# A change to a kernel

A Trainium2 kernel in Tile. Each change is traced through the code before it is run; then its result is given, and at the end why.

## The inputs

From the reference program:

~~~python
kernel_name = 'mk_conv_attn_hybrid_d4_conv_nchw96_3f3673'
~~~

The reference program's inputs, by name, type and shape:

~~~text
x: float32 [4, 96, 64, 64]
L0_conv_Win: float32 [192, 96]
L0_conv_conv_w: float32 [192, 1, 3, 3]
L0_conv_conv_b: float32 [192]
L0_conv_sel_w: float32 [4, 38, 192]
L0_conv_dt_w: float32 [4, 192, 6]
L0_conv_dt_b: float32 [4, 192]
L0_conv_A_logs: float32 [768, 16]
L0_conv_Ds: float32 [768]
L0_conv_ln_g: float32 [192]
L0_conv_ln_b: float32 [192]
L0_conv_Wout: float32 [96, 192]
L1_conv_w1: float32 [576, 96]
L1_conv_g1: float32 [576]
L1_conv_b1: float32 [576]
L1_conv_m1: float32 [576]
L1_conv_v1: float32 [576]
L1_conv_wd: float32 [576, 1, 3, 3]
L1_conv_gd: float32 [576]
L1_conv_bd: float32 [576]
L1_conv_md: float32 [576]
L1_conv_vd: float32 [576]
L1_conv_w2: float32 [96, 576]
L1_conv_g2: float32 [96]
L1_conv_b2: float32 [96]
L1_conv_m2: float32 [96]
L1_conv_v2: float32 [96]
L2_attn_w1: float32 [192, 96]
L2_attn_bn1_gamma: float32 [192]
L2_attn_bn1_beta: float32 [192]
L2_attn_bn1_mean: float32 [192]
L2_attn_bn1_var: float32 [192]
L2_attn_r: float32 [192, 192]
L2_attn_i: float32 [192, 192]
L2_attn_rb: float32 [192]
L2_attn_ib: float32 [192]
L2_attn_w2: float32 [96, 192]
L2_attn_bn2_gamma: float32 [96]
L2_attn_bn2_beta: float32 [96]
L2_attn_bn2_mean: float32 [96]
L2_attn_bn2_var: float32 [96]
L2_ffn_W1: float32 [384, 96]
L2_ffn_b1: float32 [384]
L2_ffn_W2: float32 [96, 384]
L2_ffn_b2: float32 [96]
L3_attn_Wqkv: float32 [96, 288]
L3_attn_bqkv: float32 [288]
L3_attn_Wff: float32 [96, 96]
L3_attn_bff: float32 [96]
L3_ffn_W1: float32 [384, 96]
L3_ffn_b1: float32 [384]
L3_ffn_W2: float32 [96, 384]
L3_ffn_b2: float32 [96]
~~~

## The kernel

This version passes the check below. Parts that the changes do not touch are left out, as marked.

~~~python
# ... lines 1 to 4 stand in the diff
from concourse import mybir
from concourse._compat import with_exitstack
F32 = mybir.dt.float32
F16 = mybir.dt.float16
F8 = mybir.dt.float8e5
AF = mybir.ActivationFunctionType
ALU = mybir.AluOpType
AX = mybir.AxisListType
PSUM = bass.MemoryType.PSUM
B, C, H, W = 4, 96, 64, 64
L = H * W
K, NS, R, DI = 4, 16, 6, 192
# ... lines 17 to 19 left out
CH = 512
NCH = L // CH
RPC = CH // W
NTOK = L // 128
NI, NJ = DI // 32, NS // 4
ROWB = 256
KORDER = (0, 1, 3, 2)
SCAN = {"rep_d": 3, "rep_g": 3, "rep_BC": 5, "db": 3, "hc": 5}
POOL_C = (1, 3, 6, 8, 10)
# ... lines 29 to 36 stand in the diff
COLS = [
    ("convb_a", 1), ("convb_b", 1), ("ds_a", 4), ("ds_b", 4), ("one", 1),
    ("lng_a", 1), ("lng_b", 1), ("lnb_a", 1), ("lnb_b", 1),
    ("gd", 5), ("bd", 5), ("md", 5), ("vd", 5),
    ("g2", 1), ("b2", 1), ("m2", 1), ("v2", 1),
    ("bn2_g", 1), ("bn2_b", 1), ("bn2_m", 1), ("bn2_v", 1),
    ("f2_b1", 3), ("f2_b2", 1), ("f3_b1", 3), ("f3_b2", 1), ("bff", 1),
]
PREP = [("alog", 96), ("wd", 6 * NG)]
ROWS = [
    ("convw", 9 * DI), ("g1", HID), ("b1", HID), ("m1", HID), ("v1", HID), ("g2", C), ("v2", C),
    ("bn1_g", DI), ("bn1_b", DI), ("bn1_m", DI), ("bn1_v", DI), ("bn2_g", C), ("bn2_v", C),
    ("rd", DI), ("id", DI),
]
CST = [
    ("ident", 128), ("two", 128), ("cen_a", ROWB), ("cen_b", ROWB), ("stack", 32), ("diag", 32), ("grp", C), ("mean_a", C), ("mean_b", C),
    ("cen", 128), ("mean", 128), ("r1", 128), ("r2", 128), ("mask", C),
]
def _offsets(fields):
    at, out = 0, {}
    for name, n in fields:
        out[name] = slice(at, at + n)
# ... lines 59 to 65 left out
def hybrid_kernel(ctx: ExitStack, tc: tile.TileContext, a: dict):
    pe, ac, dv = ((lambda us, banks=0, ind=False, e=e: (e, us, banks, ind)) for e in ("pe", "act", "dve"))
    wait = lambda n: ("wait", n, 0, False)
    nc = tc.nc
    mm = nc.tensor.matmul
    act = nc.scalar.activation
    load = nc.sync.dma_start
# ... lines 73 to 79 left out
    alone = []
# ... lines 81 to 83 left out
    def bank(tag="mm", turn=True):
        if alone and tag == "mm" and turn:
            tag = turns(alone)
        if tag == "mm":
            held_banks[0] += 1
        return psum.tile([128, CH], F32, name=f"ps_{tag}", tag=tag, bufs=BANKS[tag])
    held_banks, freed = [0], [0]
    def free(n=1):
        held_banks[0] -= n
# ... lines 93 to 97 left out
    def const(name, rows=slice(0, 128)):
        return cst[rows, CS[name]]
    def col(name, i=0, rows=slice(0, 128)):
        at = COL[name].start + i
# ... lines 102 to 123 left out
    def big(name):
        return bp.tile([128, 6144], F32, name=name, tag="big", bufs=2)
# ... lines 126 to 128 left out
    def tmp(name, shape=(128, CH), dtype=F32):
        if alone and dtype == F32:
            tag = turns(spare)
            if tag in SCAN:
                return pair(tag)[:, 0, : shape[1]]
        return bp.tile(list(shape), dtype, name=name, tag="tmp", bufs=TMP)
    def arrival(name):
        return bp.tile([128, CH], F32, name=name, tag="in", bufs=IN)
    def images(name, shape, zero=None, sets=2):
# ... lines 138 to 147 left out
    d_y = [images(f"y{k}_", [NCH, 256, CH]) for k in range(K)]
    d_yt = images("yt_", [NCH, DI, CH])
    d_skip = images("skip_", [NCH, DI, CH], sets=B)
    d_x1 = images("x1_", [128, H + 2, W + 2], lambda t: store(t, a["padded"]))
# ... lines 152 to 154 left out
    def split(t):
        return t.rearrange("p (a b) -> p a b", a=RPC)
# ... lines 157 to 167 left out
    skips = small.tile([128, 2, 128], F32, name="skips")
    w1 = small.tile([128, HID], F32, name="w1")
# ... lines 170 to 186 left out
    def scratch(t):
        at = 0
        def take(parts, *shape):
# ... lines 190 to 195 left out
    def first_weights():
        take = scratch(big("weights"))
# ... lines 198 to 204 left out
        nc.vector.tensor_copy(ident16, const("ident", slice(0, C))[:, :C])
# ... lines 206 to 213 left out
        nc.vector.tensor_scalar(skips[:, 0], const("ident"), ds_a, None, ALU.mult)
        nc.vector.tensor_scalar(skips[:, 1], const("two"), ds_b, None, ALU.mult)
    def later_weights():
        for t, n in ((w1, "w1_t"), (w2, "w2_t"), (wkv, "wkv"), (wq, "wq_t"), (wff, "wff"), (wa2, "wa2_t")):
            load(t, a[n])
        take = scratch(big("weights"))
# ... lines 220 to 225 left out
        yield wait(4)
# ... lines 227 to 235 left out
        for wc, lo in ((wc_a, 0), (wc_b, 128)):
# ... lines 237 to 261 left out
        take = scratch(big("weights"))
# ... lines 263 to 271 left out
        for at in (0, 1):
            load(rib[64 * at : 64 * at + 1], a["rib"][at : at + 1])
        yield wait(4)
        n = 2 * NG
        dg = take(128, n, 32)
        for part in range(3):
# ... lines 278 to 283 left out
            yield wait(1)
            store(diags[:, n * part : n * part + n, :], dg)
            yield wait(2)
# ... lines 287 to 302 left out
        for at in (0, 1):
            nc.vector.tensor_scalar(rib[64 * at : 64 * at + 1], rib[64 * at : 64 * at + 1], 64.0, None, ALU.mult)
        take = scratch(big("weights"))
        floats = []
        for n in ("f2", "f3"):
            w1f, w2f = take(128, FF), take(128, 3, C)
            load(w1f, a[f"{n}_w1_t"])
            load(w2f, a[f"{n}_w2_t"])
            floats.append((w1f, w2f))
        yield wait(3)
        for n, (w1f, w2f), (wq1, wq2, bq) in zip(("f2", "f3"), floats, ffn):
            yield dv(1.5)
# ... lines 315 to 322 left out
    def later(out, t):
        to_store.append((out, t))
    def flush():
        while to_store:
            store(*to_store.pop(0))
    def ahead(n, first, items):
        items, got = list(items), []
        for i, item in enumerate(items):
# ... lines 331 to 336 stand in the diff
        load(t, a["x"][b][:, chunk(c)])
        return t
    def arriving(b):
        return ahead(2, lambda c: fetch_image(b, c, arrival), range(NCH))
    def group_norm(b, chunks):
        st = tmp("st")[:C, : NCH * nc.vector.BN_STATS_DIM].rearrange("p (c s) -> p c s", c=NCH)
        for c, t in chunks:
            if c == 0:
                yield wait(2)
            yield dv(0.7)
            nc.vector.bn_stats(st[:, c, :], t)
        mv = bp.tile([C, 2], F32, name="gn_mv", bufs=1)
        yield dv(0.2)
        nc.vector.bn_aggr(mv, st.rearrange("p c s -> p (c s)"))
        grp = const("grp", slice(0, C))
        gm = norms_of[b] = small.tile([C, 4], F32, name=f"gn{b}")
        yield pe(0.3, 1)
        p = bank()
        mm(p[:C, 0:1], lhsT=grp, rhs=mv[:, 0:1], start=True, stop=True)
        yield dv(0.4)
        nc.vector.tensor_copy(gm[:, 0:1], p[:C, 0:1])
        free()
        nc.vector.tensor_sub(gm[:, 1:2], mv[:, 0:1], gm[:, 0:1])
        nc.vector.scalar_tensor_tensor(gm[:, 1:2], gm[:, 1:2], gm[:, 1:2], mv[:, 1:2], ALU.mult, ALU.add)
        yield pe(0.3, 1)
        p = bank()
# ... lines 363 to 368 left out
    def normalised(b, chunks, there):
        for c, t in chunks:
            if c == 0 and b > 0:
                yield wait(2)
# ... lines 373 to 376 left out
    def input_conv(b, u, c, there, done):
        while not there.issuperset(range(min(c + 3, NCH))):
            yield wait(1)
# ... lines 380 to 383 left out
        for e in (0, 1):
            for t in range(9):
                yield pe(0.9, int(t == 0), True)
                if t == 0:
                    p = bank()
                mm(p, lhsT=taps[:, t, 0:128], rhs=window(t, c + e), start=t == 0, stop=t == 8)
            yield ac(0.6)
            act(ua[:, chunk(c + e)], p, AF.Identity, bias=col("convb_a"))
            free()
        for t in range(9):
            yield pe(0.9, int(t == 0), True)
            if t == 0:
                p = bank()
            for e in (0, 1):
                mm(p[64 * e : 64 * e + 64], lhsT=taps[:, t, 128:DI], rhs=window(t, c + e), start=t == 0, stop=t == 8)
        for e in (0, 1):
            for dup in (0, 64):
                yield ac(0.6)
                act(ub[dup : dup + 64, chunk(c + e)], p[64 * e : 64 * e + 64], AF.Identity,
                    bias=col("convb_b", rows=slice(64 * e, 64 * e + 64)))
        free()
        yield ac(4.8)
        with tc.high_priority():
            cs = slice(c * CH, (c + 2) * CH)
            act(ua[:, cs], ua[:, cs], AF.Silu)
            last = act(ub[:, cs], ub[:, cs], AF.Silu)
            with tc.issue_after(last.ins) if clock[0] < 0 else nullcontext():
                nc.scalar.preload_act_table_set("natural_log_exp_and_others")
        for e in (c, c + 1):
            later(d_skip[b][e][:128], ua[:, chunk(e)])
            later(d_skip[b][e][128:], ub[:64, chunk(e)])
# ... lines 415 to 422 stand in the diff
        mm(p, lhsT=sel[:, o, 0, :], rhs=view(ua, o, c), start=True, stop=False)
        mm(p, lhsT=sel[:, o, 1, :], rhs=view(ub, o, c), start=False, stop=True)
        yield ac(0.7)
        xd = tmp("xd")
        act(xd, p, AF.Identity, bias=col("one"))
        free()
        for e in (0, 1):
            later(d_bc[o + 2 * e][i][c], xd[64 * e : 64 * e + 2 * NS])
        for part in range(3):
            yield pe(0.9, 1, part > 0)
            p = bank()
            if part < 2:
                mm(p, lhsT=dtw[:, o + 2 * part, 0:128], rhs=xd, start=True, stop=True)
                at = [(slice(0, 128), o + 2 * part, slice(0, 128))]
            else:
                for e in (0, 1):
                    mm(p[64 * e : 64 * e + 64], lhsT=dtw[:, o + 2 * e, 128:DI], rhs=xd, start=True, stop=True)
                at = [(slice(64 * e, 64 * e + 64), o + 2 * e, slice(128, DI)) for e in (0, 1)]
            yield ac(0.65)
            z = tmp("z")
            act(z, p, AF.Abs)
            yield ac(0.65)
            act(z, z, AF.Exp, scale=-1.0)
            yield ac(0.65)
            act(z, z, AF.Ln, bias=1.0)
            yield dv(0.7)
            nc.vector.scalar_tensor_tensor(p, p, 0.0, z, ALU.max, ALU.add)
            yield dv(0.85)
            g = tmp("g")
# ... lines 452 to 458 stand in the diff
                later(d_delta[k][i][c][ch], z[rows])
        traced[b].add((o, c))
    def turn(b):
        im = b % 2
        while scanned[b] < 3 * NCH:
            yield wait(1)
        parts = [big("ya"), big("yb")]
        for lo in (0, 128):
# ... lines 467 to 529 stand in the diff
    def output_norm(b, c, x, y):
        im = b % 2
        q = []
        for lo in (0, 128):
            yield pe(1.8, 1, lo > 0)
            p = bank()
            mm(p, lhsT=const("cen_a")[:, lo : lo + 128], rhs=y[0], start=True, stop=False)
            mm(p, lhsT=const("cen_b")[:, lo : lo + 128], rhs=y[1], start=False, stop=True)
            yield ac(0.7)
            s = tmp("sq")
            act(s, p, AF.Square)
            free()
            q.append(s)
        yield pe(1.8, 1)
        v = bank()
        mm(v[:C], lhsT=const("mean_a"), rhs=q[0], start=True, stop=False)
        mm(v[:C], lhsT=const("mean_b"), rhs=q[1], start=False, stop=True)
        yield ac(1.3)
        r = q[0]
        rsqrt(r[:C], v[:C])
        free()
        yield pe(1.8, 1, True)
        po = bank()
        mm(po[:C], lhsT=wc_a, rhs=y[0], start=True, stop=False)
        mm(po[:C], lhsT=wc_b, rhs=y[1], start=False, stop=True)
        yield dv(0.7)
        nc.vector.tensor_mul(po[:C], r[:C], po[:C])
        yield dv(0.75)
        nc.vector.scalar_tensor_tensor(x[:C], po[:C], wout_bias, x[:C], ALU.add, ALU.add)
        free()
# ... lines 560 to 568 stand in the diff
            ring = held["h"][:, : 8 * 8 * (W + 2)].rearrange("p (s r w) -> p s r w", s=8, r=8)
            held["wd"] = held["w"][:, : 6 * NG * 32].rearrange("p (g o x m) -> p g o x m", g=NG, o=2, x=3)
            held["ring"] = ring
            at = [(held["h"], 8 * 8 * (W + 2) + n * CH) for n in range(3)]
            at += [(held["w"], 6 * NG * 32 + 18 * (W + 2) + n * CH) for n in range(2)]
            held["spare"] = [t[:, lo : lo + CH] for t, lo in at]
# ... lines 575 to 620 stand in the diff
                po = bank()
                for q in range(NQ):
                    if q == NQ - 1:
                        yield pe(1.8)
                    mm(po[:C], lhsT=w2[:, q, :], rhs=h2[2 * q + out], start=q == 0, stop=False)
                mm(po[:C], lhsT=w2[:, NQ + out, :], rhs=h2[2 * NQ], start=False, stop=True)
                for half in (0, 1):
                    yield dv(0.6)
                    nc.vector.scalar_tensor_tensor(
                        o[half].rearrange("p (r o w) -> p r o w", o=2, w=W)[:C, :, out, :],
                        split(po[:C])[:, 4 * half : 4 * half + 4, :], t2,
# ... lines 632 to 645 stand in the diff
            for _ in range(NCH):
                while not to_norm:
# ... lines 648 to 654 stand in the diff
        mm(p, lhsT=const("cen", slice(0, x.shape[0])), rhs=x, start=True, stop=True)
        yield ac(0.7)
        r = tmp("r")
        act(r, p, AF.Square)
        yield pe(0.9, 1)
        v = bank()
        mm(v, lhsT=const("mean"), rhs=r, start=True, stop=True)
        yield ac(1.3)
        rsqrt(r, v)
        free()
        yield dv(0.85)
        if out.dtype == F8:
            nc.vector.tensor_tensor(out, r, p, ALU.mult, saturate=False)
        else:
            nc.vector.tensor_mul(out, split(r[:rows]), split(p[:rows]))
        free()
    def feed_forward(x, weights):
        wq1, wq2, bq = weights
        xq = tmp("xq", (128, CH), F8)
        yield from layer_norm(x[:C], xq)
        hq = tmp("hq", (128, 3, CH), F8)
        for m in range(3):
            yield pe(0.5, 1, m > 0)
            p = bank()
            mm(p, lhsT=wq1[:, m * 128 : (m + 1) * 128], rhs=xq, start=True, stop=True)
            yield ac(0.65)
# ... lines 681 to 684 left out
            act(acc, acc, AF.Relu, bias=bq[:, m : m + 1])
            yield ac(0.65)
            nc.scalar.activation(hq[:, m, :], acc, AF.Copy, saturate=False)
        yield pe(1.4, 1)
        p = bank()
        for m in range(3):
            mm(p[:C], lhsT=wq2[:, m, :], rhs=hq[:, m, :], start=m == 0, stop=m == 2)
        yield ac(0.65)
        acc = tmp("acc16", (128, CH), F16)
        nc.scalar.copy(acc[:C], p[:C])
        free()
        yield ac(0.65)
        act(acc[:C], acc[:C], AF.Identity, bias=bq[:C, 3:4])
        yield pe(1.4, 1)
        p = bank()
        mm(p[:C], lhsT=ident16, rhs=acc[:C], start=True, stop=False)
        mm(p[:C], lhsT=const("ident", slice(0, C))[:, :C], rhs=x[:C], start=False, stop=True)
        yield ac(0.65)
        nc.scalar.copy(x[:C], p[:C])
        free()
    def load_x(src, c):
        x = arrival("xc")
        load(x[:C], src[:C, chunk(c)])
        return x
    def spectral(b, hh):
        im = b % 2
# ... lines 711 to 787 stand in the diff
    halves_of = {}
    def layers_2_and_3(b):
        im = b % 2
        small_sums = {}
        def layer_2(c):
            x, first = load_x(d_x2[im], c), load_x(d_half[im], c)
            yield wait(3)
            yield pe(2.7, 1)
            p = bank()
            mm(p[:C], lhsT=wa2[:C, 0, :], rhs=first[:C], start=True, stop=False)
            mm(p[:C], lhsT=wa2[:, 1, :], rhs=halves_of[b][:, chunk(c)], start=False, stop=False)
            mm(p[:C], lhsT=const("ident", slice(0, C))[:, :C], rhs=x[:C], start=False, stop=True)
            yield ac(0.65)
            act(x[:C], p[:C], AF.Identity, bias=ta2)
            free()
            yield from feed_forward(x, ffn[0])
            later(d_x4[im][:C, chunk(c)], x[:C])
            yield from layer_norm(x[:C], xn_rows(c, C), C)
            kv = [tmp("kv"), tmp("kv")]
            for half, t in enumerate(kv):
                yield pe(0.9, 1, half > 0)
                p = bank()
# ... lines 810 to 818 left out
            for n in range(4):
                of = kv[n // 2][:, 2 * C * (n % 2) : 2 * C * (n % 2) + 2 * C]
# ... lines 821 to 828 left out
        def product():
            vk = small_sums["vk"]
            yield dv(0.2)
            nc.vector.tensor_mul(vk, vk, const("mask", slice(0, C)))
            yield pe(0.3, 1)
            p = bank()
            mm(p[:C, :C], lhsT=vk, rhs=wff, start=True, stop=True)
            yield dv(0.2)
            m1 = tmp("m1")[:C, :C]
            nc.vector.tensor_copy(m1, p[:C, :C])
            free()
            yield pe(0.3, 1)
            p = bank()
            mm(p[: C + 1, :C], lhsT=wq, rhs=m1, start=True, stop=True)
            yield dv(0.2)
            nc.vector.tensor_copy(m2[: C + 1], p[: C + 1, :C])
            free()
        def layer_3(c):
            x = load_x(d_x4[im], c)
            yield wait(3)
            yield pe(1.8, 1)
            p = bank()
            mm(p[:C], lhsT=m2, rhs=xn_rows(c), start=True, stop=False)
            mm(p[:C], lhsT=const("ident", slice(0, C))[:, :C], rhs=x[:C], start=False, stop=True)
            yield ac(0.65)
            act(x[:C], p[:C], AF.Identity, bias=col("bff", rows=slice(0, C)))
            free()
            yield from feed_forward(x, ffn[1])
            later(a["out"][b][:, chunk(c)], x[:C])
        return [
            Stage("spectral", 1, spectral(b, 0)),
# ... lines 860 to 866 stand in the diff
        def memory():
            u.extend([big("ua")[:, :L], big("ub")[:, :L]])
            if b > 0:
                yield from normalised(b, arriving(b), there)
                return
            chunks = [(c, fetch_image(b, c, tmp)) for c in range(NCH)]
            load(cst[:, CS["grp"]], a["cst"][:, CS["grp"]])
            load(cols, a["cols"])
            first_weights()
            yield from group_norm(b, chunks)
            yield from normalised(b, chunks, there)
        streams = [memory()]
        for c in range(0, NCH, 2):
            streams.append(input_conv(b, u, c, there, done))
# ... lines 881 to 892 stand in the diff
        out += middle(0) + layers_2_and_3(0) + front(3)
        for b in (1, 2):
            out += middle(b) + layers_2_and_3(b)
        return out
    def scans(stages):
        steps = []
        for b in range(B):
            for k in KORDER:
                for n in range(NCH):
                    steps.append({"b": b, "k": k, "c": NCH - 1 - n if k >= 2 else n, "n": n, "BC": {}, "d": {}, "g": {}})
        units = []
        for number, step in enumerate(steps):
            step["at"] = number % (K * NCH)
            u = 0
            for which, chans in enumerate(PASSES):
                for j in range(NJ):
                    for i in chans:
                        units.append({"step": step, "number": number, "u": u, "j": j, "i": i, "pass": which,
                                      "pool": u in POOL_C})
                        u += 1
        def load_states(step, j):
            t = pair("rep_BC")
            of = d_bc[step["k"]][step["b"] % 3][step["c"], 8 * j : 8 * j + 8].rearrange("(s e) l -> s (e l)", e=2)
            load(t.rearrange("p e l -> p (e l)"), of.unsqueeze(0).to_broadcast([32, 4, 2 * CH]))
            step["BC"][j] = t
        def load_channels(step, i, name):
            t = pair(f"rep_{name}")
            of = (d_delta if name == "d" else d_du)[step["k"]][step["b"] % 3][step["c"], 64 * i : 64 * i + 64]
# ... lines 921 to 929 left out
        def fetch(step, what):
            for name, i in what:
                if name == "BC":
                    load_states(step, i)
                else:
                    load_channels(step, i, name)
        both = lambda t: t.unsqueeze(1).to_broadcast([128, 2, CH])
        def inputs(x):
            x["db"] = pair("db")
            nc.gpsimd.tensor_mul(x["db"], x["step"]["g"][x["i"]], both(x["step"]["BC"][x["j"]][:, 0]))
        def decays(x, last):
            x["da"] = []
            for e in (0, 1):
                if last is not None:
                    keep(last, e)
                av = (x["step"]["k"] * NI + 2 * x["i"] + e) * NJ + x["j"]
                x["da"].append(bank("da"))
                act(x["da"][e], x["step"]["d"][x["i"]][:, e], AF.Exp, scale=aneg[:, av : av + 1])
        def states(x):
            step, u = x["step"], x["u"]
            order = slice(None, None, -1) if step["k"] >= 2 else slice(None)
            x["hc"] = pair("hc")
            x["h"] = [x["hc"][:, e] for e in (0, 1)] if x["pool"] else x["da"]
            for e in (0, 1):
                start = 0.0 if step["n"] == 0 else steps[x["number"] - 1]["last"][:, 2 * u + e : 2 * u + e + 1]
                nc.vector.tensor_tensor_scan(
                    x["h"][e][:, order], x["da"][e][:, order], x["db"][:, e, order], start, ALU.mult, ALU.add
                )
                if not x["pool"]:
                    x["made"] = nc.vector.tensor_mul(x["hc"][:, e], x["h"][e], x["step"]["BC"][x["j"]][:, 1])
        def keep(x, e):
            step, u = x["step"], x["u"]
            if step["n"] < NCH - 1:
                if "last" not in step:
                    step["last"] = sp.tile([128, NI * NJ], F32, name="state")
                end = 0 if step["k"] >= 2 else CH - 1
# ... lines 966 to 979 stand in the diff
            if first:
                step["y"] = bank("y")
            y = step["y"]
            made = None
            for m in (1, 0):
                x = group[m]
                for e in (1, 0):
                    q = 2 * m + e
                    done = mm(y[32 * q : 32 * q + 32], lhsT=const("stack"), rhs=x["hc"][:, e],
                              start=first or (x["pass"] == 0 and x["j"] == 0), stop=last or (x["pass"] == 0 and x["j"] == NJ - 1))
                    if made is None:
                        made = group[0]["made"]
                        tc.add_manual_dep(done.ins, made.ins.name, mybir.DependencyInfo(
                            mybir.DependencyClass.Sync, mybir.DependencyReason.DATA), reason="sums")
            if last:
                yt = sp.tile([128, CH], F32, name="yt")
                nc.scalar.copy(yt, y)
                to = d_y[step["k"]][step["b"] % 2][step["c"]]
                for m in (0, 1):
                    at = 128 * group[0]["pass"] + 64 * m
                    later(to[at : at + 64].rearrange("(p e) l -> e p l", e=2), yt[64 * m : 64 * m + 64])
                if group[0]["pass"] == 1:
# ... lines 1002 to 1007 left out
        for what in LOADS.values():
            fetch(steps[0], what)
        inputs(units[0])
        inputs(units[1])
        decays(units[0], None)
        for slot in range(len(units) + 6):
            clock[0] = slot
            x = units[slot] if slot < len(units) else None
            flush()
            if x is not None:
                if x["u"] == 0:
                    last = len(units) - NCH * PC
                    if slot < last:
                        rate = max(RATE, sum(s.work for s in stages if s not in behind) / (last - slot))
                    else:
                        rate = sum(s.work for s in stages) / (len(units) - slot)
                    if x["number"] > 0:
                        fetch(x["step"], LOADS[PC])
                if x["number"] + 1 < len(steps) and x["u"] in LOADS:
# ... lines 1027 to 1039 stand in the diff
                sums(group)
            for e, (us, most) in SHARE.items():
                room[e] = min(room[e] + us, most)
            tensor[0] = 0.0
            held_banks[0] -= freed[0]
            freed[0] = 0
            owed = min(owed + rate, 8.0)
            while owed > 0.0:
                did = advance(stages)
                if did is None:
# ... lines 1050 to 1052 left out
    clock, tensor = [-1], [0.0]
    room = {e: most for e, (_, most) in SHARE.items()}
    class Stage:
        def __init__(self, name, width, *streams):
            self.name, self.width, self.waiting = name, width, list(streams)
            self.work = WORK[name]
            self.active = []
        def fill(self):
            if to_store:
                return True
            while self.waiting and len(self.active) < self.width:
                stream = {"steps": self.waiting.pop(0), "was": "wait", "at": clock[0]}
                stream["next"] = next(stream["steps"], None)
                if stream["next"] is not None:
                    self.active.append(stream)
            return bool(self.active)
        def step(self, stream):
            engine, us, _, _ = stream["next"]
            stream["was"], stream["next"] = engine, next(stream["steps"], None)
            stream["at"] = clock[0]
            if stream["next"] is None:
                self.active.remove(stream)
            if engine == "wait":
                return 0.0
            self.work = max(self.work - us, 0.0)
            return us
    def fits(stream):
# ... lines 1080 to 1087 stand in the diff
        while stages and not stages[0].fill():
            stages.pop(0)
        if stages:
            banks_left = BANKS["mm"] - held_banks[0]
            for stream in stages[0].active:
                engine, us, banks, _ = stream["next"]
                if banks and banks > banks_left:
                    banks_left = 0
                elif fits(stream):
                    if engine != "wait":
                        room[engine] -= us
                    if engine == "pe":
                        tensor[0] += us
                    return stages[0].step(stream)
        return None
    def force(stages):
        while not stages[0].fill():
            stages.pop(0)
        active = stages[0].active
        flush()
        for n, stream in enumerate(active):
            if not stream["next"][2] or clock[0] < 0 or alone or held_banks[0] + stream["next"][2] <= BANKS["mm"]:
                active.append(active.pop(n))
                stages[0].step(stream)
# ... lines 1112 to 1126 left out
def _constants():
# ... lines 1128 to 1138 left out
    r1 = np.block([[c, -s], [s, c]])
    r2 = np.block([[c, s], [-s, c]])
# ... lines 1141 to 1143 left out
    cst = pack(CS, NCS, {
        "ident": np.eye(128), "two": np.tile(np.eye(64, 128), (2, 1)), "cen_a": wide[:128], "cen_b": wide[128:],
# ... lines 1146 to 1153 left out
    etab = np.concatenate([np.concatenate([c, -s], 2), np.concatenate([s, c], 2)], 0)
    gtab = np.concatenate([c, -s], 0)
# ... lines 1156 to 1165 left out
    def rows128(x, first=0):
# ... lines 1167 to 1210 left out
        at = 64 * (k // 2)
# ... lines 1212 to 1249 left out
~~~

## The check

Each version is built for the chip and then run in the instruction-level simulator with its race detector on. The run must end, and the outputs must be finite and agree with the reference within bounds. A version can fail by a data race, a semaphore race, a deadlock, NaN or inf, wrong values, a read of memory that it has not written, or a refusal by the build. The simulator fills memory that was never written with NaN and refuses most reads of bytes that still belong to an earlier tile. Tile gives a tile its slot at its first write; tiles of one tag take their slots in the order in which the code first writes them, while other ready work may be reordered; a deadlock over slots is found when the kernel is built.

## Change 1, to the kernel above

~~~diff
--- before.py
+++ after.py
@@ -1,4 +1,5 @@
 from contextlib import ExitStack, nullcontext
+from itertools import chain
 import numpy as np
 import concourse.bass as bass
 import concourse.tile as tile
@@ -29,8 +30,8 @@
 TMP, IN = 10, 5
 PC = NI * NJ // 2
 PAIRS = K * NCH * PC
-WORK = {"weights": 47.0, "turn": 40.0, "front": 417.0, "conv": 468.0,
-        "spectral": 111.2, "layer_2": 231.0, "product": 1.2, "layer_3": 153.6}
+WORK = {"weights": 47.0, "turn": 70.0, "front": 417.0, "conv": 447.0,
+        "spectral": 111.2, "layer_2": 231.0, "product": 1.2, "layer_3": 153.6, "layer_3_turn": 223.6}
 RATE = 6.0
 SHARE = {"pe": (3.0, 3.2), "act": (2.4, 3.0), "dve": (1.2, 1.7)}
 NQ, NG, NPAIR = 4, HID // 32, H // 2
@@ -331,6 +332,22 @@
             while len(got) < min(i + 1 + n, len(items)):
                 got.append(first(items[len(got)]))
             yield item, got[i]
+    def in_turn(items, make, matmuls, take, evict, depth=2):
+        made = []
+        def oldest():
+            p, item, at = made.pop(0)
+            yield take[:3] + (at,)
+            evict(p, item)
+            free()
+        for n, item in enumerate(items):
+            yield make[:3] + (n > 0,)
+            p = bank()
+            matmuls(p, item)
+            made.append((p, item, clock[0]))
+            if len(made) == depth:
+                yield from oldest()
+        while made:
+            yield from oldest()
     norms_of = [None] * B
     def fetch_image(b, c, new):
         t = new("x")[:C]
@@ -415,8 +432,10 @@
             done.add(e)
     def scan_inputs(b, u, o, c, done):
         i = b % 3
-        while not done.issuperset([c] if o == 0 else range(NCH)):
-            yield wait(1)
+        if not done.issuperset([c] if o == 0 else range(NCH)):
+            while not done.issuperset([c] if o == 0 else range(NCH)):
+                yield wait(1)
+            yield wait(2)
         ua, ub = u
         yield pe(1.8, 1)
         p = bank()
@@ -452,7 +471,7 @@
             nc.vector.tensor_mul(split(g), split(p), view(ub if part == 2 else ua, o, c))
             for rows, k, ch in at:
                 later(d_du[k][i][c][ch], g[rows])
-            yield ac(0.6, 0, True)
+            yield ac(0.6)
             nc.scalar.copy(z, p)
             free()
             for rows, k, ch in at:
@@ -467,63 +486,63 @@
             for t, k in zip(parts, (1, 3)):
                 load(t[:, :L].rearrange("p (c l) -> p c l", c=NCH),
                      d_y[k][im][:, lo : lo + 128, :].rearrange("c p l -> p c l"))
-            yield wait(10)
-            m, weights = (128, const("ident")) if lo == 0 else (64, const("two")[:, :64])
-            for c in reversed(range(NCH)):
-                yield pe(1.9, 1, True)
-                p = bank()[:m]
+            def fetch(c):
+                y, u = arrival("ypart"), arrival("ypart")
+                load(y, d_y[0][im][c, lo : lo + 128])
+                load(u[: min(128, DI - lo)], d_skip[b][c, lo : min(lo + 128, DI)])
+                return y, u
+            whole = lo == 0
+            m, add = (128, const("ident")) if whole else (64, const("two")[:, :64])
+            skip = skips[:, 0] if whole else skips[:64, 1, :64]
+            def added(p, of):
+                c, (y, u) = of
+                p = p[:m]
                 for n, t in enumerate(parts):
                     rhs = t[:, :L].rearrange("p (w h) -> p h w", h=H)[:, c * RPC : (c + 1) * RPC, :]
-                    mm(split(p), lhsT=weights, rhs=rhs, start=n == 0, stop=n == 1)
-                yield ac(0.6)
+                    mm(split(p), lhsT=add, rhs=rhs, start=n == 0, stop=False)
+                mm(p, lhsT=add, rhs=y, start=False, stop=False)
+                mm(p, lhsT=skip, rhs=u[: skip.shape[0]], start=False, stop=True)
+            def stored(p, of):
                 s = tmp("yrow")[:m]
-                nc.scalar.copy(s, p)
-                free()
-                later(d_yt[im][c][lo : lo + m], s)
+                nc.scalar.copy(s, p[:m])
+                later(d_yt[im][of[0]][lo : lo + m], s)
+            chunks = ahead(1, fetch, reversed(range(NCH)))
+            first = next(chunks)
+            yield wait(10)
+            yield from in_turn(chain([first], chunks), pe(3.8, 1), added, ac(0.6), stored)
             yield wait(2)
     def scan_outputs(b, done):
-        parts = lambda c: [of[c] for of in (d_skip[b], d_yt[b % 2], d_y[0][b % 2], d_y[2][b % 2])]
         there = lambda c: scanned[b] >= 4 * NCH - c
-        def fetch(*of):
-            s = arrival("ypart")
-            at = 0
-            for x in of:
-                load(s[at : at + x.shape[0]], x)
-                at += x.shape[0]
-            return s
+        def fetch(c):
+            out = []
+            for of in (d_yt[b % 2][c], d_y[2][b % 2][c]):
+                for part in (of[:128], of[128:]):
+                    s = arrival("ypart")
+                    load(s[: part.shape[0]], part)
+                    out.append(s[: part.shape[0]])
+            return out[0], out[2], out[1], out[3]
         coming = None
         for c in reversed(range(NCH)):
             while not there(c):
                 yield wait(1)
             if coming is None:
-                coming = [fetch(of[:128]) for of in parts(c)]
+                coming = fetch(c)
                 yield wait(3)
-            whole, coming = coming, None
-            yield pe(1.8, 1)
-            p = bank()
-            for n in range(4):
-                if n == 2:
-                    yield pe(1.8)
-                mm(p, lhsT=const("ident") if n else skips[:, 0], rhs=whole[n], start=n == 0, stop=n == 3)
-            yield ac(0.6)
-            y = [tmp("yrow")]
-            nc.scalar.copy(y[0], p)
-            free()
-            skip, yt, y0, y2 = parts(c)
-            stacked = [fetch(skip[128:], yt[128:]), fetch(y0[128:]), fetch(y2[128:])]
-            yield wait(2)
-            yield pe(2.7, 1)
-            p = bank()
-            for n, s in enumerate(stacked):
-                mm(p, lhsT=const("two") if n else skips[:, 1], rhs=s, start=n == 0, stop=n == 2)
-            yield ac(0.6)
-            y.append(tmp("yrow"))
-            nc.scalar.copy(y[1], p)
-            free()
+            parts, coming = coming, None
+            y = []
+            for name, of in (("ident", parts[:2]), ("two", parts[2:])):
+                yield pe(1.8, 1, name == "two")
+                p = bank()
+                for n, s in enumerate(of):
+                    mm(p, lhsT=const(name, slice(0, s.shape[0])), rhs=s, start=n == 0, stop=n == 1)
+                yield ac(0.6)
+                y.append(tmp("yrow"))
+                nc.scalar.copy(y[-1], p)
+                free()
             x = tmp("xc")
             load(x[:C], a["x"][b][:, chunk(c)])
             if c > 0 and there(c - 1):
-                coming = [fetch(of[:128]) for of in parts(c - 1)]
+                coming = fetch(c - 1)
             yield from output_norm(b, c, x, y)
             yield wait(1)
             done.add(c)
@@ -560,9 +579,8 @@
         later(d_x1[im][:C, 1 + c * RPC : 1 + (c + 1) * RPC, 1 : W + 1], split(x[:C]))
     def conv_block(b):
         im = b % 2
-        held = {}
+        held = {"read": 0}
         quads = [list(range(q, min(q + 4, NG))) for q in range(0, NG, 4)]
-        slot = 0
         def memory():
             held["w"], held["h"] = big("wd"), big("h1")
             load(held["w"][:, : 6 * NG * 32].rearrange("p (g m) -> p g m", m=32), diags)
@@ -575,46 +593,52 @@
             yield dv(0.3)
             for edge in (0, W + 1):
                 nc.vector.memset(ring[:, :, :, edge : edge + 1], 0.0)
-        def hidden(xin, g, ready):
-            nonlocal slot
-            yield pe(0.9, 1, True)
-            p = bank()
-            for r in range(4):
-                mm(p[32 * r : 32 * r + 32], lhsT=w1[:, 32 * g : 32 * g + 32], rhs=xin[:, r : r + 15 : 2, 1 : W + 1],
-                   start=True, stop=True)
-            yield ac(0.6)
-            h = held["ring"][:, slot % 8]
-            slot += 1
-            act(h[:, :, 1 : W + 1], split(p), AF.Relu)
-            free()
-            ready.append(h)
+        def expansions():
+            yield from memory()
+            for c in reversed(range(NCH // 2)):
+                while max(2 * c - 1, 0) not in done or held.get("xin") is not None:
+                    yield wait(1)
+                at = 6 * NG * 32
+                xin = held["w"][:, at : at + 18 * (W + 2)].rearrange("p (r w) -> p r w", r=18)
+                load(xin, d_x1[im][:, 16 * c : 16 * c + 18, :])
+                held["xin"] = xin
+                yield wait(3)
+                for g in range(NG):
+                    while len(ready) - held["read"] == 8:
+                        yield wait(1)
+                    yield pe(0.9, 1, True)
+                    p = bank()
+                    for n in range(4):
+                        mm(p[32 * n : 32 * n + 32], lhsT=w1[:, 32 * g : 32 * g + 32], rhs=xin[:, n : n + 15 : 2, 1 : W + 1],
+                           start=True, stop=True)
+                    yield ac(0.6)
+                    h = held["ring"][:, len(ready) % 8]
+                    act(h[:, :, 1 : W + 1], split(p), AF.Relu)
+                    free()
+                    ready.append((h, clock[0]))
         def rows(c):
-            at = 6 * NG * 32
-            xin = held["w"][:, at : at + 18 * (W + 2)].rearrange("p (r w) -> p r w", r=18)
-            load(xin, d_x1[im][:, 16 * c : 16 * c + 18, :])
-            yield wait(3)
-            h2, ready = [], []
-            for g in quads[0]:
-                yield from hidden(xin, g, ready)
+            h2 = []
             for q, groups in enumerate(quads):
-                coming = list(quads[q + 1]) if q + 1 < len(quads) else []
-                here, ready = ready, []
-                for out in ((0, 1) if len(groups) == 4 else (0,)):
+                first = held["read"]
+                while len(ready) < first + len(groups) or (ready[first + len(groups) - 1][1] == clock[0] and not alone):
+                    yield wait(1)
+                xin, here = held["xin"], [h for h, _ in ready[first : first + len(groups)]]
+                outs = (0, 1) if len(groups) == 4 else (0,)
+                for out in outs:
                     where = [(i, out) for i in range(4)] if len(groups) == 4 else [(i, o) for o in (0, 1) for i in (0, 1)]
-                    yield pe(2.7, 1, out > 0)
+                    yield pe(2.7, 1, True)
                     p = bank()
                     for dx in range(3):
                         for n, (i, o) in enumerate(where):
                             mm(p[32 * n : 32 * n + 32], lhsT=held["wd"][:, groups[i], o, dx, :],
                                rhs=here[i][:, :, dx : dx + W], start=dx == 0, stop=dx == 2)
+                    if out == outs[-1]:
+                        held["read"] += len(groups)
                     yield ac(0.8)
                     h = held["spare"][len(h2) // 2] if len(h2) % 2 == 0 else tmp("h2")
                     act(h, p, AF.Relu, bias=td[:, q : q + 1], scale=sd[:, q : q + 1])
                     free()
                     h2.append(h)
-                    for _ in range(2):
-                        if coming:
-                            yield from hidden(xin, coming.pop(0), ready)
             o = [tmp("o"), tmp("o")]
             for out in (0, 1):
                 yield pe(2.7, 1, out > 0)
@@ -632,14 +656,14 @@
                         xin[:C, 8 * half + 1 + out : 8 * half + 8 + out : 2, 1 : W + 1], ALU.add, ALU.add,
                     )
                 free()
+            held["xin"] = None
             for half in (0, 1):
                 later(d_x2[im][:C, chunk(2 * c + half)], o[half][:C])
                 to_norm.append((o[half], 2 * c + half))
-        done, to_norm = set(), []
+        done, to_norm, ready = set(), [], []
         def blocks():
-            yield from memory()
             for c in reversed(range(NCH // 2)):
-                while max(2 * c - 1, 0) not in done:
+                while held.get("xin") is None:
                     yield wait(1)
                 yield from rows(c)
         def norms():
@@ -648,7 +672,7 @@
                     yield wait(1)
                 x, c = to_norm.pop(0)
                 yield from layer_norm(x[:C], xn_rows(c, C), C)
-        return [Stage("conv", 3, norms(), scan_outputs(b, done), blocks())]
+        return [Stage("conv", 4, norms(), scan_outputs(b, done), blocks(), expansions())]
     def layer_norm(x, out, rows=128):
         yield pe(0.9, 1)
         p = bank()
@@ -711,77 +735,66 @@
         tok = xn.rearrange("p a b -> p b a")
         hs = slice(hh * C, (hh + 1) * C)
         d = big("d").rearrange("p (h n) -> p h n", h=C)
-        for g in range(16):
-            yield pe(0.7, 1, g > 0)
-            p = bank()
+        def times(p, g):
             for e in range(4):
                 for s in (0, 64):
                     mm(p[s : s + 64, e * C : (e + 1) * C], lhsT=tok[:, g * 4 + e, :], rhs=wa1[:, hs],
                        start=True, stop=True)
-            yield dv(0.8)
+        def diagonal(p, g):
             nc.vector.scalar_tensor_tensor(
                 d[:, :, g * 4 : g * 4 + 4].rearrange("p h n -> p n h"),
                 p[:, : 4 * C].rearrange("p (n h) -> p n h", n=4), 0.0,
                 rdid[:, hs].unsqueeze(1).to_broadcast([128, 4, C]), ALU.max, ALU.mult,
             )
-            free()
             if g == 0:
                 for at in (0, 64):
                     one = d[at : at + 1, :, 0]
                     nc.vector.tensor_add(one, one, rib[at : at + 1, hs])
-        z = big("z").rearrange("p (k h) -> p k h", k=64)
-        for g in range(C // 8):
-            yield pe(0.7, 1, g > 0)
-            p = bank()
-            for e in range(8):
-                for s in (0, 64):
-                    mm(p[s : s + 64, e * 64 : (e + 1) * 64], lhsT=d[:, g * 8 + e, :],
-                       rhs=const("r1")[:, s : s + 64], start=True, stop=True)
-            yield ac(1.1)
-            nc.scalar.copy(z[:, :, g * 8 : g * 8 + 8], p.rearrange("p (h k) -> p k h", h=8))
-            free()
+        yield from in_turn(range(16), pe(0.7, 1), times, dv(0.8), diagonal)
         def table(name, g, n):
             t = arrival("tab").rearrange("p (a b) -> p a b", a=n)
             load(t, a[name][:, g * n : g * n + n, :])
             return t
+        def transform(of, r):
+            def product(p, g):
+                for e in range(8):
+                    for s in (0, 64):
+                        mm(p[s : s + 64, e * 64 : (e + 1) * 64], lhsT=of[:, g * 8 + e, :],
+                           rhs=const(r)[:, s : s + 64], start=True, stop=True)
+            return product
+        tables = ahead(2, lambda g: table("etab", g, 4), range(16))
+        first = next(tables)
+        z = big("z").rearrange("p (k h) -> p k h", k=64)
+        yield from in_turn(
+            range(C // 8), pe(0.7, 1), transform(d, "r1"), ac(1.1),
+            lambda p, g: nc.scalar.copy(z[:, :, g * 8 : g * 8 + 8], p.rearrange("p (h k) -> p k h", h=8)))
         f = big("f").rearrange("p (h k) -> p h k", h=C)
-        for g, tab in ahead(2, lambda g: table("etab", g, 4), range(16)):
-            if g == 0:
-                yield wait(3)
-            yield pe(0.7, 1, True)
-            p = bank()
+        def twiddled(p, of):
+            g, tab = of
             for e in range(4):
                 mm(p[:, e * C : (e + 1) * C], lhsT=tab[:, e, :], rhs=z[:, g * 4 + e, :], start=True, stop=True)
-            yield ac(0.9)
-            act(f[:, :, g * 4 : g * 4 + 4].rearrange("p h k -> p k h"),
-                p[:, : 4 * C].rearrange("p (k h) -> p k h", k=4), AF.Relu)
-            free()
+        yield from in_turn(
+            chain([first], tables), pe(0.7, 1), twiddled, ac(0.9),
+            lambda p, of: act(f[:, :, of[0] * 4 : of[0] * 4 + 4].rearrange("p h k -> p k h"),
+                              p[:, : 4 * C].rearrange("p (k h) -> p k h", k=4), AF.Relu))
+        tables = ahead(2, lambda g: table("gtab", g, 8), range(8))
+        first = next(tables)
         v = big("v").rearrange("p (n h) -> p n h", n=64)
-        for g in range(C // 8):
-            yield pe(0.7, 1, g > 0)
-            p = bank()
-            for e in range(8):
-                for s in (0, 64):
-                    mm(p[s : s + 64, e * 64 : (e + 1) * 64], lhsT=f[:, g * 8 + e, :],
-                       rhs=const("r2")[:, s : s + 64], start=True, stop=True)
-            yield ac(1.1)
-            nc.scalar.copy(v[:, :, g * 8 : g * 8 + 8].rearrange("p n h -> p h n"),
-                           p.rearrange("p (h n) -> p h n", h=8))
-            free()
+        yield from in_turn(
+            range(C // 8), pe(0.7, 1), transform(f, "r2"), ac(1.1),
+            lambda p, g: nc.scalar.copy(v[:, :, g * 8 : g * 8 + 8].rearrange("p n h -> p h n"),
+                                        p.rearrange("p (h n) -> p h n", h=8)))
         yf = big("y")[:, :L]
         y = yf.rearrange("p (a b) -> p a b", a=64)
         load(yf[C:], a["zeros"][: 128 - C])
-        for g, tab in ahead(2, lambda g: table("gtab", g, 8), range(8)):
-            if g == 0:
-                yield wait(3)
-            yield pe(1.2, 1, True)
-            p = bank()
+        def back(p, of):
+            g, tab = of
             for e in range(8):
                 mm(p[:C, e * 64 : (e + 1) * 64], lhsT=v[:, g * 8 + e, :], rhs=tab[:, e, :], start=True, stop=True)
-            yield ac(1.1)
-            nc.scalar.copy(y[:C, :, g * 8 : g * 8 + 8].rearrange("p a b -> p b a"),
-                           p[:C].rearrange("p (b a) -> p b a", b=8))
-            free()
+        yield from in_turn(
+            chain([first], tables), pe(1.2, 1), back, ac(1.1),
+            lambda p, of: nc.scalar.copy(y[:C, :, of[0] * 8 : of[0] * 8 + 8].rearrange("p a b -> p b a"),
+                                         p[:C].rearrange("p (b a) -> p b a", b=8)))
         halves_of[b] = yf
         if hh == 0:
             later(d_half[im], yf[:C])
@@ -860,7 +873,8 @@
             Stage("spectral", 1, spectral(b, 1)),
             Stage("layer_2", 3, *(layer_2(c) for c in range(NCH))),
             Stage("product", 1, product()),
-            Stage("layer_3", 3, *(layer_3(c) for c in range(NCH))),
+            Stage("layer_3", 3, *(layer_3(c) for c in range(NCH))) if b not in (1, 2) else
+            Stage("layer_3_turn", 4, turn(b + 1), *(layer_3(c) for c in range(NCH))),
         ]
     def front(b):
         u, there, done = [], set(), set()
@@ -881,12 +895,12 @@
             for e in (c, c + 1):
                 streams.append(scan_inputs(b, u, 0, e, done))
         streams += [scan_inputs(b, u, 1, c, done) for c in range(NCH)]
-        return [Stage("front", 3, *streams)]
+        return [Stage("front", 3 if b == 0 else 4, *streams)]
     PASSES = ((0, 1), (2,))
     scanned = [0] * B
     traced = [set() for _ in range(B)]
     def middle(b):
-        return [Stage("turn", 1, turn(b))] + conv_block(b)
+        return ([] if b >= 2 else [Stage("turn", 1, turn(b))]) + conv_block(b)
     def plan():
         stats = (group_norm(b, arriving(b)) for b in range(1, B))
         out = [Stage("weights", 2, later_weights(), *stats)] + front(1) + front(2)
@@ -966,14 +980,14 @@
                 to = step["last"][:, 2 * u : 2 * u + 2]
                 if not x["pool"]:
                     nc.scalar.copy(to[:, e : e + 1], x["h"][e][:, end : end + 1])
-                elif e == 1:
-                    nc.scalar.copy(to, x["hc"][:, :, end])
+                elif e == 0:
+                    nc.gpsimd.tensor_copy(to, x["hc"][:, :, end])
         def product(x):
             x["made"] = nc.gpsimd.tensor_mul(x["hc"], x["hc"], both(x["step"]["BC"][x["j"]][:, 1]))
         due = {}
         for at in range(1, len(units), 2):
             group = units[at - 1 : at + 1]
-            when = max(at - 1 + n + (3 if x["pool"] else 2) for n, x in enumerate(group))
+            when = at + 2
             due.setdefault(when, []).append(group)
         def sums(group):
             step, first, last = group[0]["step"], group[0]["j"] == 0, group[1]["j"] == NJ - 1
@@ -1027,13 +1041,13 @@
                     if x["u"] == 4:
                         need(steps[x["number"] + 1])
                     fetch(steps[x["number"] + 1], LOADS[x["u"]])
-            if slot + 2 < len(units):
-                inputs(units[slot + 2])
             if slot + 1 < len(units):
                 decays(units[slot + 1], units[slot - 1] if slot > 0 else None)
             if 0 < slot <= len(units):
                 if units[slot - 1]["pool"]:
                     product(units[slot - 1])
+            if slot + 2 < len(units):
+                inputs(units[slot + 2])
             if x is not None:
                 states(x)
             for group in due.get(slot, ()):
@@ -1080,8 +1094,11 @@
         engine, us, banks, ind = stream["next"]
         if engine == "wait":
             return clock[0] >= stream["at"] + us
-        if not (ind or stream["was"] in ("wait", engine) or stream["at"] < clock[0]):
-            if stream["was"] != "pe" or tensor[0] > 2.6:
+        was, at = stream["was"], stream["at"]
+        if type(ind) is int:
+            ind, was, at = False, "pe", ind
+        if not (ind or was in ("wait", engine) or at < clock[0]):
+            if (was, engine) != ("pe", "act") or tensor[0] > 1.9:
                 return False
         return room[engine] >= us / 2
     def advance(stages):
~~~

### Trace

1. Hunks in order.
- `chain` is imported; `WORK` gains `layer_3_turn`.
- `in_turn` is new and keeps up to two `mm` banks open.
- `scan_inputs` gains `wait(2)`; one `ac` step loses its flag.
- `turn` gains two `arrival` tiles per chunk (tag `in`, `IN = 5`) and two matmuls, four now into one bank; it now reads `d_y[0]` and `d_skip`.
- `scan_outputs` fetches four `in` tiles from `d_yt` and `d_y[2]`.
- `conv_block`: `expansions` is a stream of its own over `ring`, `xin`, `ready`, `held["read"]`; width 4.
- `spectral` goes through `in_turn`; tables are fetched earlier.
- `layer_3_turn` (width 4) runs `turn(b + 1)` beside `layer_3` for b = 1, 2; `front` has width 4 for b > 0; `middle` drops `turn` for b >= 2.
- `keep` copies on GpSimd at `e == 0`; `when = at + 2`; `inputs` moves behind `product`.
- `fits` accepts an integer `ind`.

2. Scan loop. NI = 6, NJ = 4, PC = 12; there are 128 steps and 1536 units. In slot s the code writes `keep(s-1)`, `product(s-1)`, `inputs(s+2)`, `states(s)`, then sums. For group (0, 1), unit 1 is a pool unit: states in slot 1, product in slot 2, sums in slot 3. For group (6, 7), `group[0]["made"]` is set in slot 7 and read in slot 9. The last group, at = 1535, is due in slot 1537, inside `range(len(units) + 6)`. `db` holds s, s+1, s+2: three tiles for `"db": 3`.

3. Is the GpSimd copy legal and in time? The Trainium skill, "GPSIMD Engine Reference", gives that engine no PSUM access. The branch runs only for pool units, and both `x["hc"]` and `step["last"]` are in SBUF. `states` wrote both halves of `hc` one slot earlier. The copy is written before the in-place `product`, and Tile tracks that dependency on the tile. The state is read eleven slots later.

4. `turn` shapes. lo = 0: `y` and `u` have 128 rows, with `ident` and `skips[:, 0]`. lo = 128: `y` is rows 128:256 with `two[:, :64]`; `u[:64]` is `d_skip` rows 128:192; `skips[:64, 1, :64]` reads `u[:64]` only. One `start`, one `stop`, same partitions. With `KORDER = (0, 1, 3, 2)`, `scanned[b] >= 24` covers k = 0, 1, 3, so `d_y[0]` is there. `turn(b + 1)` writes `d_yt[(b+1) % 2]`, whose last reader was the conv stage of image b-1.

5. `scan_outputs`. `out` is yt[:128], yt[128:], y2[:128], y2[128:]; the return order 0, 2, 1, 3 pairs the halves. `yt[128:]` has 64 rows and meets `const("two", slice(0, 64))`. The sum is skip·D + y0 + y1 + y3 + y2 as before. The next four tiles are fetched after the matmuls on the previous four: at most 4 of 5 slots.

6. `ring`. Writes go to `len(ready) % 8`. The first eight fill slots 0 to 7; the ninth stops at `len(ready) - held["read"] == 8`. `read` grows by 4 only after the last `out` matmuls of a quad are written, so slot 0 is rewritten behind its readers. `xin` is reloaded only once `held["xin"] = None`, which follows the residual reads. `blocks` starts only when `xin` is set, which is after `memory()`. The load of `d_x1` follows `done.add`, which follows `wait(1)` and the flush.

7. `spectral`. `next(tables)` takes three `in` tiles before `z`; nothing else in a stage of width 1 uses the tag. The `gtab` tiles come after the last `etab` matmul. `big` still alternates d, z, f, v, y on two slots. `clock[0]` is an `int` and `n > 0` a `bool`, so `type(ind) is int` separates them.

8. `turn` alone (b = 0, 1). `ahead(1, ...)` fetches chunks 7 and 6 at `next(chunks)`: four tiles. Chunk 5 is fetched after chunk 7's matmuls are written. Four of five slots suffice.

9. `layer_3_turn`: do five `in` slots suffice? Each `layer_3` stream holds `x = load_x(...)`, an `arrival`, from its load to the store after `feed_forward`. Three streams hold 3 tiles and `turn` holds 4: 7 against 5.

10. Is a cycle formed? Take the stage starting with `scanned[b+1] >= 24`. `fill` runs `turn` first: y7, u7, y6, u6 take slots 1 to 4, then `wait(10)`. `layer_3(0)` takes slot 5. The load of `x` for chunk 1 has no slot.
- After `wait(3)`, chunk 0 writes its first `mm` bank, at 1.8 of a room of 3.2.
- Chunk 1's `pe(1.8, 1)` fits at 1.4 >= 0.9, or a slot later. That is before slot 10 and before chunk 0's remaining six banks (two in `layer_norm`, three `m`, two closing ones make seven less none; corrected: seven banks remain).
- Tiles of tag `mm` are first written in code order. Chunk 1's bank is opened by `lhsT=m2, rhs=xn_rows(c)` with `start=True`, which needs no `x`.

11. That last fact weakens step 10: the first write of the bank can proceed, so later banks are not blocked by the order of tag `mm` alone. The bank stays held, though, since the second matmul reads `x[:C]`. Chunk 2 may do the same, and then two `mm` slots are pinned by streams without `x`. Chunk 0's `layer_norm` holds `p` while it asks for `v`: two more slots. The pinned streams' own later banks are also written among chunk 0's: chunk 1's `layer_norm` bank, first written by a matmul reading `x`, comes within a few slots, ahead of chunk 0's closing banks and most likely ahead of `turn`'s first bank at slot 10. That write needs `x` of chunk 1. This needs a slot, freed only by chunk 0's store or by `turn`'s matmuls, and both need later `mm` tiles. The cycle closes, and the build finds it.

12. Does the overlap occur? `turn(2)` opens near slot 384·2 + 288 = 1056 and `turn(3)` near 1440. From the printed costs, image 1 needs about 45 slots for `turn`, 110 for conv, 60 for spectral, 55 for `layer_2` and 35 to 45 for `layer_3`, from slot 672 or later if `front(3)` runs over. That ends around 1000 to 1050 with little stall allowance. If `layer_3` is still loading chunks when `turn` opens, or at its second `wait(10)` for lo = 128, four slots are held for ten slots and step 11 repeats. If `layer_3` has ended first, step 8 applies and nothing blocks. The lines that end the `owed` loop, `need` and `scanned` are left out.

13. Banks. `in_turn` holds one bank while asking for a second, as `layer_norm` does; four such streams share `BANKS["mm"]`, whose value is left out. `front` at width 4 raises `tmp` use to four `xd` plus `z` and `g`, near `TMP = 10`; pending stores free theirs without needing later tiles.

14. Weighing. Steps 2 to 8 close without a race, an unwritten read or an illegal operand. The one printed shortfall is 7 live `in` tiles on 5 slots in `layer_3_turn`, with a cycle through the `mm` order when the two kinds of stream overlap as in step 10. The overlap depends on timing that is close by the estimate of step 12, so a pass remains possible. The forecast is a deadlock over slots, found when the kernel is built.

Verdict before the run: it deadlocks (chance of passing: 40 in 100).

### Result

The version deadlocked.

~~~text
DeadlockException: Deadlock detected!
Tile xc_30388 (needed by I-30389, InstDMACopy from kernel.py::731) is waiting for a slot of tag 'in' of pool 'beside' (bufs=5); all of that tag's slots are held by xc_30386, ypart_30378, ypart_30379, ypart_30382, ypart_30383.
If the tiles on a line above must be live at the same time, raise bufs= for their tag or give some of them another tag.
  line 1263, in kernel: with tile.TileContext(nc) as tc:
~~~

## Trying a fix

Steps 9 to 11 found it: the message's four `ypart` tiles are the two pairs of `turn`, `xc_30386` is the first chunk of `layer_3`, and `xc_30388` is the second, refused among 5 slots. Beside three `x` tiles, `turn` may hold only one pair.

~~~diff
--- before.py
+++ after.py
@@ -507,5 +507,5 @@
                 nc.scalar.copy(s, p[:m])
                 later(d_yt[im][of[0]][lo : lo + m], s)
-            chunks = ahead(1, fetch, reversed(range(NCH)))
+            chunks = ahead(1 if b < 2 else 0, fetch, reversed(range(NCH)))
             first = next(chunks)
             yield wait(10)
~~~

With `ahead(0, ...)` the next pair is fetched only after the matmuls on the previous pair are written, so `turn` holds 2 tiles and `layer_3` 3: exactly 5. Every slot wait then points at earlier code. No yield moves, so the bank order is unchanged, and images 0 and 1 keep their prefetch. The remaining risk is a hidden second fault, such as `tmp` slots under four `layer_3` streams once `turn` has ended, or a later race. A pass is more likely. Chance of passing: 73 in 100.

The patched version passed the check.

The patched version passed, so two live `ypart` tiles beside three `xc` fit tag `in`; it was not run on a chip. The patch cures the fault for the check and gives up the prefetch in `turn(2)` and `turn(3)`. "Every slot wait then points at earlier code" is too wide: three `layer_2` streams start with two `arrival` tiles each, six on 5 slots, and the sixth waits for matmuls written later. That wait is no deadlock: the matmul that frees the first slot needs neither the sixth tile nor work that is held up behind it, and the patched version passed with it.

## Why change 1 failed

Tiles of one tag that must be live together need that many `bufs`: the message states this rule, and tag `in` has 5. The passing kernel also called `load_x`, but there `layer_3` ran its three streams alone, and `turn` had its own stage and took no `arrival`. The change removed both protections. The message does not name the rest of the cycle, so the path through the `mm` banks is likely, not shown.

On a chip. The build stops while the instructions are being ordered, so no program exists and nothing reaches a chip.

The trace in hindsight. Steps 9 and 10 decided it, with the count of live tiles and the order in which they take the slots.

Step 12's slot counts were estimates that rest in part on left-out pacing lines. The result settles that the streams overlap; the nearly adjacent ids make it likely that `turn` was already open when the stage began. Which image failed is not named.

Step 11's cycle through `mm` is likely but unconfirmed by the message. Step 13 rested on the left-out `BANKS["mm"]`; the patched version keeps `in_turn` and all three stages of width 4 (`conv`, `front`, `layer_3_turn`), and passes. Step 6 is loose where it says that `read` grows by 4: the code adds `len(groups)`, which is smaller for a quad that takes the `else` branch of `where`; its conclusion stands. Step 14 is wrong to call the 7 tiles on 5 slots the one printed shortfall: three `layer_2` streams hold 6 on the same 5, though their release does not close a cycle.

To carry over. When a change merges streams into one stage or adds a prefetch, add up for each shared tag the tiles all streams hold at once, prefetch depth included, and compare with `bufs`. If the sum is over, check whether the holders' release needs the waiting tile, or work that is held up behind it.
